# Reordering of the scalar engine's group-0 normalisation work and of the vector engine's absolute-value pass in the masked-adjacency pipeline

A Trainium2 kernel in raw Bass, reviewed for correctness before it was run.

## The reference

~~~python
import numpy as np
import jax
import jax.numpy as jnp
def _softmax(x, axis=-1):
    return jax.nn.softmax(x, axis=axis)
def _gelu(x):
    return jax.nn.gelu(x, approximate=True)
def _silu(x):
    return jax.nn.silu(x)
def _sigmoid(x):
    return jax.nn.sigmoid(x)
def _layernorm(x, axis=-1, eps=1e-05):
    m = jnp.mean(x, axis=axis, keepdims=True)
    v = jnp.var(x, axis=axis, keepdims=True)
    return (x - m) / jnp.sqrt(v + eps)
def _scatter_add(tgt, idx, src, axis=0):
    return tgt.at[idx].add(src)
def _segment_sum(src, seg, n):
    return jax.ops.segment_sum(src, seg, n)
kernel_name = 'mk_adj_preln_d1_adj_r2_cf4238'
def setup_inputs(seed: int=0):
    np.random.seed(seed)
    _w = jnp.asarray
    def _rec_inputs():
        import jax
        import jax.numpy as jnp
        _gk = jax.random.key(seed)
        x = -0.0002037 + 1 * jax.random.normal(jax.random.fold_in(_gk, 1), (5000, 128), jnp.float32)
        _a = jax.random.bernoulli(jax.random.fold_in(_gk, 2), 0.0004, (5000, 5000))
        _a = jnp.logical_or(_a, jnp.swapaxes(_a, -1, -2))
        _a = jnp.logical_or(_a, jnp.eye(5000, dtype=bool))
        _af = _a.astype(jnp.float32)
        adj = _af
        return (x, adj)
    x, adj = _rec_inputs()
    def _L0_gnn_setup():
        import jax, jax.numpy as jnp
        import numpy as np
        N = 5000
        F = 128
        C = 16
        AL = 0.1
        EPS = 1e-12
        key = jax.random.key(seed)
        k1, k2, k3, k4 = jax.random.split(key, 4)
        A = (jax.random.uniform(k1, (N, N)) > 0.99).astype(jnp.float32)
        x = jax.random.normal(k2, (N, F), dtype=jnp.float32)
        h0 = jax.random.normal(k3, (N, F), dtype=jnp.float32)
        labels = jax.random.randint(k4, (N,), 0, C)
        y = jax.nn.one_hot(labels, C, dtype=jnp.float32)
        return {'input': x, 'A': A, 'h0': h0, 'y': y}
    _L0_gnn_all = _L0_gnn_setup()
    _L0_gnn_in = {k: v for k, v in _L0_gnn_all.items() if k in ('h0', 'y')}
    del _L0_gnn_all
    return {'x': x, 'adj': adj, 'L0_gnn_h0': _L0_gnn_in['h0'], 'L0_gnn_y': _L0_gnn_in['y']}
def reference(x, adj, L0_gnn_h0, L0_gnn_y):
    import jax
    import jax.numpy as jnp
    def _L0_gnn_ref(input, A, h0, y):
        import jax, jax.numpy as jnp
        import numpy as np
        N = 5000
        F = 128
        C = 16
        AL = 0.1
        EPS = 1e-12
        adj = A * (y @ y.T)
        row_l1 = jnp.maximum(jnp.sum(jnp.abs(adj), axis=1, keepdims=True), EPS)
        adj = adj / row_l1
        support = adj @ input
        return (1.0 - AL) * support + AL * h0
    h = jnp.maximum(_layernorm(x, axis=-1), 0.0)
    x = x + _L0_gnn_ref(h, adj, L0_gnn_h0, L0_gnn_y)
    return x
_drawn_inputs = setup_inputs
def setup_inputs(seed=0):
    import zlib
    import numpy as np
    out = dict(_drawn_inputs(seed))
    spreads = {}
    factors = {}
    for name, (base, spread) in spreads.items():
        noise = np.random.default_rng([zlib.crc32(name.encode()), seed]).standard_normal(out[name].shape)
        drawn = base * np.exp(spread * noise) if base else spread * noise
        out[name] = jnp.asarray(drawn.astype(out[name].dtype))
    for name, factor in factors.items():
        out[name] = (out[name] * factor).astype(out[name].dtype)
    return out
~~~

## The kernel before

This version passed the check below.

~~~python
from contextlib import ExitStack
import concourse.bass as bass
from concourse import mybir
def build_masked_adjacency(nc, x, adj_t, h0, y, y_t, out, *, N):
    F32, BF16, F16 = mybir.dt.float32, mybir.dt.bfloat16, mybir.dt.float16
    U8, U16, I32 = mybir.dt.uint8, mybir.dt.uint16, mybir.dt.int32
    ALU, ACT, AX = mybir.AluOpType, mybir.ActivationFunctionType, mybir.AxisListType
    P, B, F = x.shape
    C = y.shape[2]
    NB = N // P
    FULL = NB * P
    REM = N - FULL
    assert B == NB + 1
    BANKS = 8
    HALF = BANKS // 2
    GW = BANKS * P
    NG = B // BANKS
    LW = N - (NG - 1) * GW
    ROUND = [4, 3, 3, 3]
    RB = sum(ROUND)
    START = [sum(ROUND[:q]) for q in range(len(ROUND))]
    Q = len(ROUND)
    ROUNDS = NB // RB
    CHUNKS = Q * ROUNDS
    WITH_ABS = (1, 3, 6, 8, 10)
    W = 2 * F + 1
    SCALE = 2048.0
    ALPHA, EPS_L1, EPS_LN = 0.1, 1e-12, 1e-5
    PART = 10
    LAB_N = 500
    RK = 500
    RC = REM * N // RK
    CHECKS = 2 * CHUNKS - len(WITH_ABS)
    BADS = NG * CHECKS + 5
    with ExitStack() as ctx:
        def sb(name, shape, dt):
            return ctx.enter_context(nc.sbuf_tensor(name, shape, dt))
        def sem(name):
            return ctx.enter_context(nc.semaphore(name))
        a_ring = sb("a_ring", [P, RB, GW], F32)
        m_ring = sb("m_ring", [P, RB, GW], BF16)
        x_sb = sb("x_sb", [P, B, F], F32)
        h0_sb = sb("h0_sb", [P, B, F], F32)
        h_full = sb("h_full", [P, 2, PART, F], F32)
        h_sb = sb("h_sb", [P, B, W], F16)
        label_row = sb("label_row", [P, N], BF16)
        scratch = sb("scratch", [P, N], F32)
        junk = [sb(f"junk{n}", [P, max(ROUND) * GW], U8) for n in range(2)]
        m_rem = sb("m_rem", [P, N], BF16)
        a_rem_check = sb("a_rem_check", [RC, RK], F32)
        y_sb = sb("y_sb", [P, B, C], F32)
        class_row = sb("class_row", [P, C], F32)
        class_col = sb("class_col", [C, 1], I32)
        class_w = sb("class_w", [C, P], BF16)
        label_col = sb("label_col", [P, B], F32)
        one_hot_sum = sb("one_hot_sum", [P, B], F32)
        stats = sb("stats", [P, B, 6], F32)
        mean = sb("mean", [P, B], F32)
        shift = sb("shift", [P, B], F32)
        var = sb("var", [P, B], F32)
        tmp = sb("tmp", [P, B], F32)
        root = sb("root", [P, B], F32)
        rstd = sb("rstd", [P, B], F32)
        bad = sb("bad", [P, BADS], F32)
        bad_seen = sb("bad_seen", [P, BADS], F32)
        bad_p = sb("bad_p", [P, 1], F32)
        ones = sb("ones", [P, P], F32)
        flag = sb("flag", [P, 1], I32)
        recip = sb("recip", [P, BANKS], F32)
        l1 = sb("l1", [P, BANKS], F32)
        ps = ctx.enter_context(nc.psum_tensor("ps", [P, BANKS, 512], F32))
        g_adj, g_m, g_abs, g_h, g_rows = (a_ring[:, s, 0:P] for s in range(5))
        g_yi, g_yj = a_ring[0:C, 5, 0:P], a_ring[0:C, 6, 0:P]
        a_rem = scratch[0:REM, :]
        ABS = max(ROUND) * GW // 2
        m_abs = scratch[:, 0:ABS].bitcast(BF16).rearrange("p (s i) -> p s i", i=GW)
        part_sb = scratch[:, ABS:ABS + BANKS * F].rearrange("p (k f) -> p k f", f=F)
        out_sb = scratch[:, ABS + BANKS * F:ABS + 2 * BANKS * F].rearrange("p (k f) -> p k f", f=F)
        y_tmp = h_full[:, 0, 0:B * C // F, :].rearrange("p b f -> p (b f)").rearrange("p (b c) -> p b c", c=C)
        yt_sb = m_ring[0:C, :, :].rearrange("c s i -> c (s i)")[:, 0:2 * N]
        y_loaded, yt_loaded, h0_loaded = sem("y_loaded"), sem("yt_loaded"), sem("h0_loaded")
        x_loaded = [sem(f"x_loaded{n}") for n in range(B // PART)]
        rem_loaded, rem_check_loaded = sem("rem_loaded"), sem("rem_check_loaded")
        a_loaded = [sem(f"a_loaded{q}") for q in range(Q)]
        classes_ready, class_w_ready = sem("classes_ready"), sem("class_w_ready")
        m_rem_cleared, ones_ready = sem("m_rem_cleared"), sem("ones_ready")
        labels_spread, label_row_ready, pool_step = sem("labels_spread"), sem("label_row_ready"), sem("pool_step")
        var_ready, root_ready, affine_ready = sem("var_ready"), sem("root_ready"), sem("affine_ready")
        relu_ready, h_ready = sem("relu_ready"), sem("h_ready")
        rem_masked, masked, abs_ready, abs_used = sem("rem_masked"), sem("masked"), sem("abs_ready"), sem("abs_used")
        checked, m_used, rows_ready = sem("checked"), sem("m_used"), sem("rows_ready")
        out_stored, tail_stored = sem("out_stored"), [sem(f"tail_stored{n}") for n in range(2)]
        dve_step, bad_cleared = sem("dve_step"), sem("bad_cleared")
        base_ready, l1_ready, recip_ready = sem("base_ready"), sem("l1_ready"), sem("recip_ready")
        hi_added = sem("hi_added")
        bad_ready, bad_summed, flag_ready = sem("bad_ready"), sem("bad_summed"), sem("flag_ready")
        g_yi_loaded, g_loaded, g_summed = sem("g_yi_loaded"), sem("g_loaded"), sem("g_summed")
        g_yy_ready, g_m_step, g_m_ready = sem("g_yy_ready"), sem("g_m_step"), sem("g_m_ready")
        g_l1_ready, g_recip_ready, g_base_ready = sem("g_l1_ready"), sem("g_recip_ready"), sem("g_base_ready")
        g_rows_ready, g_stored = sem("g_rows_ready"), sem("g_stored")
        block = ctx.enter_context(nc.Block())
        def checks_before(c):
            return 2 * c - sum(k < c for k in WITH_ABS)
        def value(eng, v):
            return v if isinstance(v, int) else eng.snap(eng.to_reg(v))
        def wait(eng, semaphore, v):
            if not isinstance(v, int) or v > 0:
                eng.wait_ge(semaphore, v)
        def groups(eng, body):
            body(0, GW)
            with eng.Fori(1, NG - 1) as g:
                body(g, GW)
            body(NG - 1, LW)
        def ring_chunks(g):
            return [(r * Q + q, r, q, slice(START[q], START[q] + ROUND[q])) for r in range(ROUNDS) for q in range(Q)]
        def steps_of_block(eng, b, body):
            body(b * B, NB, REM)
            with eng.Fori(0, NB - 1) as t:
                body(b * B + t + 1, t, P)
            body(b * B + NB, NB - 1, P)
        def blocks(eng, body):
            with eng.Fori(0, NB) as b:
                body(b, P)
            body(NB, REM)
        def if_needed(eng, path):
            eng.wait_ge(flag_ready, 1)
            found = eng.value_load(flag[0:1, 0:1], min_val=0, max_val=1)
            with eng.If(found > 0):
                path()
        @block.sync
        def _(sp):
            sp.dma_start(yt_sb.bitcast(F32), y_t[:, :]).then_inc(yt_loaded, 16)
            sp.dma_start(y_sb[:, :, :], y[:, :, :]).then_inc(y_loaded, 16)
            def load_group(g, w):
                for c, r, q, blocks in ring_chunks(g):
                    masked_before = value(sp, g * NB + (r - 1) * RB + blocks.stop)
                    checked_before = value(sp, g * CHECKS + (checks_before(c - Q + 1) if r else checks_before(c - Q + 1 + CHUNKS) - CHECKS))
                    if r or not (isinstance(g, int) and g == 0):
                        sp.wait_ge(masked, masked_before)
                        sp.wait_ge(checked, checked_before)
                    j = (r * RB + blocks.start) * P
                    sp.dma_start(a_ring[:, blocks, 0:w],
                                 adj_t[j:j + ROUND[q] * P, bass.ds(g * GW, w)].rearrange("(b p) i -> p b i", p=P),
                                 ).then_inc(a_loaded[q], 16)
                    if isinstance(g, int) and g == 0 and c == 0:
                        sp.dma_start(a_rem, adj_t[FULL:N, :]).then_inc(rem_loaded, 16)
                        sp.dma_start(a_rem_check[:, :], adj_t[FULL:N, :].rearrange("r (s k) -> (r s) k", k=RK)).then_inc(rem_check_loaded, 16)
                        for n in range(B // PART):
                            bs = slice(n * PART, (n + 1) * PART)
                            sp.dma_start(x_sb[:, bs, :], x[:, bs, :]).then_inc(x_loaded[n], 16)
                    if isinstance(g, int) and g == 0 and c == 2 * Q:
                        sp.dma_start(h0_sb[:, :, :], h0[:, :, :]).then_inc(h0_loaded, 16)
            groups(sp, load_group)
            for n in range(2):
                sp.wait_ge(rows_ready, (NG - 1) * BANKS + (n + 1) * HALF)
                sp.dma_start(out[:, B - BANKS + n * HALF:B - BANKS + (n + 1) * HALF, :],
                             out_sb[:, n * HALF:(n + 1) * HALF, :]).then_inc(tail_stored[n], 16)
            for n in range(2):
                sp.wait_ge(tail_stored[n], 16)
            def general_path():
                sp.wait_ge(out_stored, 16 * (NG - 1))
                sp.sem_inc(g_stored, 16)
                sp.sem_inc(g_summed, 1)
                def load_block(b, w):
                    sp.dma_start(g_yi[:, 0:w], y_t[:, bass.ds(b * P, w)]).then_inc(g_yi_loaded, 16)
                    def load_step(n, t, rows):
                        sp.wait_ge(g_summed, n + 1)
                        sp.dma_start(g_adj[0:rows, 0:w], adj_t[bass.ds(t * P, rows), bass.ds(b * P, w)]).then_inc(g_loaded, 16)
                        sp.dma_start(g_yj[:, 0:rows], y_t[:, bass.ds(t * P, rows)]).then_inc(g_loaded, 16)
                    steps_of_block(sp, b, load_step)
                    sp.wait_ge(g_rows_ready, b + 2)
                    sp.dma_start(out[:, bass.ds(b, 1), :].rearrange("p o f -> p (o f)"), g_rows).then_inc(g_stored, 16)
                blocks(sp, load_block)
                sp.wait_ge(g_stored, 16 * (B + 1))
            if_needed(sp, general_path)
        @block.gpsimd
        def _(pool):
            nc.gpsimd.iota(class_col[:, :], pattern=[[0, 1]], base=1, channel_multiplier=1).then_inc(pool_step, 1)
            pool.wait_ge(pool_step, 1)
            nc.gpsimd.tensor_copy(class_w[:, :], class_col[:, 0:1].to_broadcast([C, P])).then_inc(class_w_ready, 1)
            for c in range(C):
                last = nc.gpsimd.memset(class_row[:, c:c + 1], c + 1.0)
            last.then_inc(classes_ready, 1)
            nc.gpsimd.memset(h_sb[:, :, 2 * F:W], 1.0).then_inc(ones_ready, 1)
            nc.gpsimd.memset(ones[:, :], 1.0).then_inc(ones_ready, 1)
            nc.gpsimd.memset(m_rem[:, :], 0.0).then_inc(m_rem_cleared, 1)
            with pool.Fori(0, NG - 1) as g:
                pool.wait_ge(rows_ready, (g + 1) * BANKS)
                pool.dma_start(out[:, bass.ds(g * BANKS, BANKS), :], out_sb[:, :, :]).then_inc(out_stored, 16)
            pool.wait_ge(out_stored, 16 * (NG - 1))
        @block.scalar
        def _(act):
            for k in range(N // LAB_N):
                act.wait_ge(labels_spread, k + 1)
                nc.scalar.activation(label_row[:, k * LAB_N:(k + 1) * LAB_N], ps[:, k % BANKS, 0:LAB_N],
                                     ACT.Copy).then_inc(label_row_ready, 1)
            def relu_part(n):
                wait(act, h_ready, n - 1)
                for b in range(PART):
                    c = n * PART + b
                    made = nc.scalar.activation(h_full[:, n % 2, b, :], x_sb[:, c, :], ACT.Relu,
                                                bias=shift[:, c:c + 1], scale=rstd[:, c:c + 1])
                made.then_inc(relu_ready, 1)
            def junk_writer(k):
                return k - 1 if k >= 2 else -((CHECKS - 1 - k) % 2)
            act.wait_ge(bad_cleared, 1)
            def check_signs(g, w, k, blocks):
                wait(act, checked, g * CHECKS + junk_writer(k))
                nc.scalar.activation(junk[k % 2][:, 0:(blocks.stop - blocks.start) * w].rearrange("p (b i) -> p b i", i=w),
                                     a_ring[:, blocks, 0:w], ACT.Relu, scale=-1.0,
                                     accum_out=bad[:, bass.ds(g * CHECKS + k, 1)]).then_inc(checked, 1)
            def check_group(g, w):
                for c, r, q, blocks in ring_chunks(g):
                    act.wait_ge(a_loaded[q], 16 * (g * ROUNDS + r + 1))
                    nb = ROUND[q]
                    k = checks_before(c)
                    wait(act, checked, g * CHECKS + junk_writer(k))
                    nc.scalar.activation(junk[k % 2][:, 0:nb * w].rearrange("p (b i) -> p b i", b=nb),
                                         a_ring[:, :, :].bitcast(U16)[:, blocks, 0:2 * w:2], ACT.Copy,
                                         accum_out=bad[:, bass.ds(g * CHECKS + k, 1)]).then_inc(checked, 1)
                    if c not in WITH_ABS:
                        check_signs(g, w, k + 1, blocks)
                    if isinstance(g, int) and g == 0:
                        if c == 0:
                            act.wait_ge(var_ready, 1)
                            nc.scalar.activation(root[:, :], var[:, :], ACT.Sqrt).then_inc(root_ready, 1)
                        elif c <= B // PART:
                            if c == 1:
                                act.wait_ge(affine_ready, 1)
                            relu_part(c - 1)
            groups(act, check_group)
            rb = NG * CHECKS
            act.wait_ge(rem_check_loaded, 16)
            act.wait_ge(checked, rb)
            nc.scalar.activation(junk[0][0:RC, 0:RK], a_rem_check[:, :].bitcast(U16)[:, 0:2 * RK:2], ACT.Copy,
                                 accum_out=bad[0:RC, rb:rb + 1]).then_inc(checked, 1)
            nc.scalar.activation(junk[1][0:RC, 0:RK], a_rem_check[:, :], ACT.Relu, scale=-1.0,
                                 accum_out=bad[0:RC, rb + 1:rb + 2]).then_inc(checked, 1)
        @block.tensor
        def _(pe):
            pe.wait_ge(yt_loaded, 16)
            pe.wait_ge(class_w_ready, 1)
            for k in range(N // LAB_N):
                if k >= BANKS:
                    pe.wait_ge(label_row_ready, k - BANKS + 1)
                nc.tensor.matmul(ps[:, k % BANKS, 0:LAB_N], class_w[:, :],
                                 yt_sb[:, 2 * k * LAB_N + 1:2 * (k + 1) * LAB_N:2],
                                 start=True, stop=True).then_inc(labels_spread, 1)
            pe.wait_ge(label_row_ready, N // LAB_N)
            pe.wait_ge(ones_ready, 2)
            def sum_group(g, w):
                first = isinstance(g, int) and g == 0
                sizes = [min(P, w - P * k) for k in range(BANKS)]
                for c, r, q, blocks in ring_chunks(g):
                    width = W - 1 if c in WITH_ABS else W
                    for s in range(blocks.start, blocks.stop):
                        b = r * RB + s
                        if first and b % PART == 0:
                            pe.wait_ge(h_ready, b // PART + 1)
                        if b == 0:
                            wait(pe, rows_ready, BANKS * g)
                        pe.wait_ge(masked, g * NB + b + 1)
                        for k, m in enumerate(sizes):
                            mm = nc.tensor.matmul(ps[0:m, k, 0:width], m_ring[:, s, k * P:k * P + m],
                                                  h_sb[:, b, 0:width], start=(b == 0), stop=(b == NB - 1))
                        mm.then_inc(m_used, 1)
                    if c in WITH_ABS:
                        pe.wait_ge(abs_ready, g * len(WITH_ABS) + WITH_ABS.index(c) + 1)
                        for s in range(ROUND[q]):
                            for k, m in enumerate(sizes):
                                mm = nc.tensor.matmul(ps[0:m, k, W - 1:W], m_abs[:, s, k * P:k * P + m],
                                                      h_sb[:, 0, W - 1:W], start=False, stop=False)
                        mm.then_inc(abs_used, 1)
                    if c == CHUNKS - 2:
                        if first:
                            pe.wait_ge(rem_masked, 1)
                        for k, m in enumerate(sizes):
                            nc.tensor.matmul(ps[0:m, k, 0:W], m_rem[:, bass.ds(g * GW + k * P, m)], h_sb[:, NB, :],
                                             start=False, stop=False)
            groups(pe, sum_group)
            pe.wait_ge(bad_ready, 1)
            pe.wait_ge(rows_ready, BANKS * NG)
            nc.tensor.matmul(ps[:, 0, 0:1], ones[:, :], bad_p[:, :], start=True, stop=True).then_inc(bad_summed, 1)
            def general_path():
                pe.sem_inc(g_rows_ready, 1)
                def sum_block(b, w):
                    pe.wait_ge(g_yi_loaded, 16 * (b + 1))
                    def sum_step(n, t, rows):
                        first, last = rows == REM, isinstance(t, int) and t == NB - 1
                        pe.wait_ge(g_loaded, 32 * (n + 1))
                        nc.tensor.matmul(ps[:, 0, 0:P], g_yj, g_yi, start=True,
                                         stop=True).then_inc(g_yy_ready, 1)
                        pe.wait_ge(g_m_ready, n + 1)
                        if first:
                            pe.wait_ge(g_rows_ready, b + 1)
                        nc.tensor.matmul(ps[:, 1, 0:F], g_m[0:rows, :], g_h[0:rows, :], start=first, stop=last)
                        nc.tensor.matmul(ps[:, 2, 0:1], g_abs[0:rows, :], ones[0:rows, 0:1], start=first,
                                         stop=last).then_inc(g_summed, 1)
                    steps_of_block(pe, b, sum_step)
                blocks(pe, sum_block)
            if_needed(pe, general_path)
        @block.vector
        def _(dve):
            steps = [0]
            def wait_own(ins):
                steps[0] += 1
                ins.then_inc(dve_step, 1)
                dve.wait_ge(dve_step, steps[0])
            nc.vector.memset(bad[:, :], 0.0).then_inc(bad_cleared, 1)
            dve.wait_ge(bad_cleared, 1)
            dve.wait_ge(y_loaded, 16)
            dve.wait_ge(classes_ready, 1)
            wait_own(nc.vector.tensor_tensor(y_tmp[:, :, :], y_sb[:, :, :],
                                             class_row[:, :].rearrange("p (o c) -> p o c", o=1).to_broadcast([P, B, C]), ALU.mult))
            wait_own(nc.vector.reduce_sum(label_col[:, :], y_tmp[:, :, :], AX.X))
            yb = NG * CHECKS + 2
            nc.vector.scalar_tensor_tensor(y_tmp[:, :, :], y_sb[:, :, :], 1.0, y_sb[:, :, :], ALU.is_equal,
                                           ALU.not_equal, accum_out=bad[:, yb:yb + 1])
            wait_own(nc.vector.reduce_sum(one_hot_sum[:, :], y_sb[:, :, :], AX.X))
            nc.vector.tensor_scalar(tmp[:, 0:NB], one_hot_sum[:, 0:NB], 1.0, 0.0, ALU.not_equal, ALU.add,
                                    accum_out=bad[:, yb + 1:yb + 2])
            wait_own(nc.vector.tensor_scalar(tmp[0:REM, NB:B], one_hot_sum[0:REM, NB:B], 1.0, 0.0, ALU.not_equal, ALU.add,
                                             accum_out=bad[0:REM, yb + 2:yb + 3]))
            def find_variance():
                for b in range(B):
                    if b % PART == 0:
                        dve.wait_ge(x_loaded[b // PART], 16)
                    st = nc.vector.bn_stats(stats[:, b, :], x_sb[:, b, :])
                wait_own(st)
                wait_own(nc.vector.tensor_tensor(mean[:, :], stats[:, :, 1], stats[:, :, 4], ALU.subtract))
                wait_own(nc.vector.tensor_tensor(var[:, :], mean[:, :], mean[:, :], ALU.mult))
                wait_own(nc.vector.scalar_tensor_tensor(var[:, :], var[:, :], F / 4.0, stats[:, :, 2], ALU.mult, ALU.add))
                wait_own(nc.vector.tensor_tensor(var[:, :], var[:, :], stats[:, :, 5], ALU.add))
                nc.vector.tensor_scalar(var[:, :], var[:, :], 1.0 / F, EPS_LN, ALU.mult, ALU.add).then_inc(var_ready, 1)
                wait_own(nc.vector.tensor_tensor(mean[:, :], stats[:, :, 1], stats[:, :, 4], ALU.add))
            def find_affine():
                dve.wait_ge(root_ready, 1)
                wait_own(nc.vector.reciprocal(rstd[:, :], root[:, :]))
                wait_own(nc.vector.tensor_tensor(tmp[:, :], rstd[:, :], rstd[:, :], ALU.mult))
                wait_own(nc.vector.tensor_tensor(tmp[:, :], tmp[:, :], var[:, :], ALU.mult))
                wait_own(nc.vector.tensor_scalar(tmp[:, :], tmp[:, :], -0.5 * SCALE, 1.5 * SCALE, ALU.mult, ALU.add))
                wait_own(nc.vector.tensor_tensor(rstd[:, :], rstd[:, :], tmp[:, :], ALU.mult))
                nc.vector.scalar_tensor_tensor(shift[:, :], mean[:, :], -0.5, rstd[:, :], ALU.mult,
                                               ALU.mult).then_inc(affine_ready, 1)
            def split_part(part):
                bs = slice(part * PART, (part + 1) * PART)
                full = h_full[:, part % 2, :, :]
                dve.wait_ge(relu_ready, part + 1)
                wait_own(nc.vector.tensor_copy(h_sb[:, bs, 0:F], full))
                nc.vector.tensor_tensor(h_sb[:, bs, F:2 * F], full, h_sb[:, bs, 0:F], ALU.subtract).then_inc(h_ready, 1)
            def mask_remainder():
                dve.wait_ge(m_rem_cleared, 1)
                dve.wait_ge(rem_loaded, 16)
                nc.vector.scalar_tensor_tensor(m_rem[0:REM, :], label_row[0:REM, :], label_col[0:REM, NB:B], a_rem,
                                               ALU.is_equal, ALU.mult).then_inc(rem_masked, 1)
            def finish_group(g):
                bs = bass.ds(g * BANKS, BANKS)
                dve.wait_ge(h0_loaded, 16)
                wait(dve, rows_ready, BANKS * g)
                nc.vector.scalar_tensor_tensor(part_sb[:, :, :], h0_sb[:, bs, :], ALPHA, x_sb[:, bs, :], ALU.mult,
                                               ALU.add).then_inc(base_ready, 1)
                dve.wait_ge(m_used, (g + 1) * NB)
                nc.vector.tensor_scalar(l1[:, :], ps[:, :, 2 * F], EPS_L1, SCALE / (1.0 - ALPHA), ALU.max,
                                        ALU.mult).then_inc(l1_ready, 1)
                dve.wait_ge(l1_ready, g + 1)
                nc.vector.reciprocal(recip[:, :], l1[:, :]).then_inc(recip_ready, 1)
                wait(dve, out_stored, 16 * g)
                dve.wait_ge(recip_ready, g + 1)
                dve.wait_ge(base_ready, g + 1)
                for k in range(BANKS):
                    nc.vector.scalar_tensor_tensor(part_sb[:, k, :], ps[:, k, 0:F], recip[:, k:k + 1], part_sb[:, k, :],
                                                   ALU.mult, ALU.add).then_inc(hi_added, 1)
                for k in range(BANKS):
                    dve.wait_ge(hi_added, g * BANKS + k + 1)
                    nc.vector.scalar_tensor_tensor(out_sb[:, k, :], ps[:, k, F:2 * F], recip[:, k:k + 1],
                                                   part_sb[:, k, :], ALU.mult, ALU.add).then_inc(rows_ready, 1)
            def mask_group(g, w):
                first = isinstance(g, int) and g == 0
                labels = label_row[:, bass.ds(g * GW, w)]
                for c, r, q, blocks in ring_chunks(g):
                    dve.wait_ge(a_loaded[q], 16 * (g * ROUNDS + r + 1))
                    for s in range(blocks.start, blocks.stop):
                        b = r * RB + s
                        wait(dve, m_used, g * NB + b - RB + 1)
                        nc.vector.scalar_tensor_tensor(m_ring[:, s, 0:w], labels, label_col[:, b:b + 1],
                                                       a_ring[:, s, 0:w], ALU.is_equal, ALU.mult).then_inc(masked, 1)
                    if c in WITH_ABS:
                        n = g * len(WITH_ABS) + WITH_ABS.index(c)
                        wait(dve, abs_used, n)
                        dve.wait_ge(masked, g * NB + r * RB + blocks.stop)
                        nc.vector.tensor_scalar(m_abs[:, 0:ROUND[q], 0:w].bitcast(U16), m_ring[:, blocks, 0:w].bitcast(U16),
                                                0x7FFF, None, ALU.bitwise_and).then_inc(abs_ready, 1)
                    if first and c == 0:
                        mask_remainder()
                        find_variance()
                    if first and c == 1:
                        find_affine()
                    if first and 2 <= c < 2 + B // PART:
                        split_part(c - 2)
                    if not first and c == 0:
                        finish_group(g - 1)
            dve.wait_ge(label_row_ready, N // LAB_N)
            groups(dve, mask_group)
            finish_group(NG - 1)
            dve.wait_ge(checked, NG * CHECKS + 2)
            wait_own(nc.vector.tensor_scalar(bad_seen[:, :], bad[:, :], 0.0, None, ALU.not_equal))
            nc.vector.reduce_sum(bad_p[:, :], bad_seen[:, :], AX.X).then_inc(bad_ready, 1)
            dve.wait_ge(bad_summed, 1)
            nc.vector.tensor_scalar(flag[:, :], ps[:, 0, 0:1], 0.0, None, ALU.is_gt).then_inc(flag_ready, 1)
            def general_path():
                def mask_block(b, w):
                    def mask_step(n, t, rows):
                        dve.wait_ge(g_yy_ready, n + 1)
                        nc.vector.tensor_tensor(g_m[0:rows, :], g_adj[0:rows, :], ps[0:rows, 0, 0:P], ALU.mult).then_inc(g_m_step, 1)
                        nc.vector.tensor_tensor(g_h[0:rows, :], h_sb[0:rows, bass.ds(t, 1), 0:F].rearrange("p o f -> p (o f)"),
                                                h_sb[0:rows, bass.ds(t, 1), F:2 * F].rearrange("p o f -> p (o f)"), ALU.add)
                        dve.wait_ge(g_m_step, n + 1)
                        nc.vector.scalar_tensor_tensor(g_abs[0:rows, :], g_m[0:rows, :], -1.0, g_m[0:rows, :], ALU.mult, ALU.max).then_inc(g_m_ready, 1)
                    steps_of_block(dve, b, mask_step)
                    dve.wait_ge(g_summed, (b + 1) * B + 1)
                    nc.vector.tensor_scalar(l1[:, 0:1], ps[:, 2, 0:1], EPS_L1, SCALE / (1.0 - ALPHA), ALU.max,
                                            ALU.mult).then_inc(g_l1_ready, 1)
                    dve.wait_ge(g_l1_ready, b + 1)
                    nc.vector.reciprocal(recip[:, 0:1], l1[:, 0:1]).then_inc(g_recip_ready, 1)
                    nc.vector.scalar_tensor_tensor(part_sb[:, 0, :], h0_sb[:, bass.ds(b, 1), :].rearrange("p o f -> p (o f)"),
                                                   ALPHA, x_sb[:, bass.ds(b, 1), :].rearrange("p o f -> p (o f)"),
                                                   ALU.mult, ALU.add).then_inc(g_base_ready, 1)
                    dve.wait_ge(g_base_ready, b + 1)
                    dve.wait_ge(g_recip_ready, b + 1)
                    dve.wait_ge(g_stored, 16 * (b + 1))
                    nc.vector.scalar_tensor_tensor(g_rows[:, :], ps[:, 1, 0:F], recip[:, 0:1],
                                                   part_sb[:, 0, :], ALU.mult, ALU.add).then_inc(g_rows_ready, 1)
                blocks(dve, mask_block)
            if_needed(dve, general_path)
def kernel(x, adj, L0_gnn_h0, L0_gnn_y):
    import numpy as np
    import concourse.bacc as bacc
    from concourse import mybir
    from concourse.bass_utils import run_bass_kernel_spmd
    x, adj, h0, y = (np.asarray(a) for a in (x, adj, L0_gnn_h0, L0_gnn_y))
    n, p = x.shape[0], 128
    blocks = -(-n // p)
    def in_blocks(a):
        full = np.zeros((blocks * p, a.shape[1]), a.dtype)
        full[:n] = a
        return np.ascontiguousarray(full.reshape(blocks, p, -1).transpose(1, 0, 2))
    nc = bacc.Bacc("TRN2", target_bir_lowering=False, num_devices=1)
    arrays = {
        "x": in_blocks(x),
        "adj_t": np.ascontiguousarray(adj.T),
        "h0": in_blocks(h0),
        "y": in_blocks(y),
        "y_t": np.ascontiguousarray(y.T),
    }
    handles = [nc.dram_tensor(name, a.shape, mybir.dt.from_np(a.dtype), kind="ExternalInput").ap()
               for name, a in arrays.items()]
    handles.append(nc.dram_tensor("result", arrays["x"].shape, mybir.dt.float32, kind="ExternalOutput").ap())
    build_masked_adjacency(nc, *handles, N=n)
    got = run_bass_kernel_spmd(nc, [arrays], core_ids=[0])
    return got.results[0]["result"].transpose(1, 0, 2).reshape(blocks * p, -1)[:n]
~~~

## The change

The change removes stalls between the engines. In group 0 the scalar engine now does the square root and the ReLU parts between its two adjacency checks, one chunk later, when their inputs should already be ready. The vector engine now makes the absolute values of a chunk after the first mask of the next chunk, so that the wait for that chunk's last mask is covered by useful work. The arithmetic and the semaphore totals are meant to stay the same.

~~~diff
--- before.py
+++ after.py
@@ -217,18 +217,18 @@
                     wait(act, checked, g * CHECKS + junk_writer(k))
                     nc.scalar.activation(junk[k % 2][:, 0:nb * w].rearrange("p (b i) -> p b i", b=nb),
                                          a_ring[:, :, :].bitcast(U16)[:, blocks, 0:2 * w:2], ACT.Copy,
                                          accum_out=bad[:, bass.ds(g * CHECKS + k, 1)]).then_inc(checked, 1)
+                    if isinstance(g, int) and g == 0:
+                        if c == 1:
+                            act.wait_ge(var_ready, 1)
+                            nc.scalar.activation(root[:, :], var[:, :], ACT.Sqrt).then_inc(root_ready, 1)
+                        if 2 <= c < 2 + B // PART:
+                            if c == 2:
+                                act.wait_ge(affine_ready, 1)
+                            relu_part(c - 2)
                     if c not in WITH_ABS:
                         check_signs(g, w, k + 1, blocks)
-                    if isinstance(g, int) and g == 0:
-                        if c == 0:
-                            act.wait_ge(var_ready, 1)
-                            nc.scalar.activation(root[:, :], var[:, :], ACT.Sqrt).then_inc(root_ready, 1)
-                        elif c <= B // PART:
-                            if c == 1:
-                                act.wait_ge(affine_ready, 1)
-                            relu_part(c - 1)
             groups(act, check_group)
             rb = NG * CHECKS
             act.wait_ge(rem_check_loaded, 16)
             act.wait_ge(checked, rb)
@@ -373,24 +373,30 @@
                 for k in range(BANKS):
                     dve.wait_ge(hi_added, g * BANKS + k + 1)
                     nc.vector.scalar_tensor_tensor(out_sb[:, k, :], ps[:, k, F:2 * F], recip[:, k:k + 1],
                                                    part_sb[:, k, :], ALU.mult, ALU.add).then_inc(rows_ready, 1)
+            def make_abs(g, w, c, place):
+                r, blocks = place
+                n = g * len(WITH_ABS) + WITH_ABS.index(c)
+                wait(dve, abs_used, n)
+                dve.wait_ge(masked, g * NB + r * RB + blocks.stop)
+                nc.vector.tensor_scalar(m_abs[:, 0:blocks.stop - blocks.start, 0:w].bitcast(U16),
+                                        m_ring[:, blocks, 0:w].bitcast(U16), 0x7FFF, None,
+                                        ALU.bitwise_and).then_inc(abs_ready, 1)
             def mask_group(g, w):
                 first = isinstance(g, int) and g == 0
                 labels = label_row[:, bass.ds(g * GW, w)]
+                previous = None
                 for c, r, q, blocks in ring_chunks(g):
                     dve.wait_ge(a_loaded[q], 16 * (g * ROUNDS + r + 1))
                     for s in range(blocks.start, blocks.stop):
                         b = r * RB + s
                         wait(dve, m_used, g * NB + b - RB + 1)
                         nc.vector.scalar_tensor_tensor(m_ring[:, s, 0:w], labels, label_col[:, b:b + 1],
                                                        a_ring[:, s, 0:w], ALU.is_equal, ALU.mult).then_inc(masked, 1)
-                    if c in WITH_ABS:
-                        n = g * len(WITH_ABS) + WITH_ABS.index(c)
-                        wait(dve, abs_used, n)
-                        dve.wait_ge(masked, g * NB + r * RB + blocks.stop)
-                        nc.vector.tensor_scalar(m_abs[:, 0:ROUND[q], 0:w].bitcast(U16), m_ring[:, blocks, 0:w].bitcast(U16),
-                                                0x7FFF, None, ALU.bitwise_and).then_inc(abs_ready, 1)
+                        if s == blocks.start and c - 1 in WITH_ABS:
+                            make_abs(g, w, c - 1, previous)
+                    previous = r, blocks
                     if first and c == 0:
                         mask_remainder()
                         find_variance()
                     if first and c == 1:
~~~

## The check

The check is the build for the chip, then a run in the instruction-level simulator with its race detector on. The run must end, and the outputs must be finite and agree with the reference within bounds. The ways it can end:

A. it passes
B. a data race: two accesses to the same memory (SBUF, PSUM or DRAM) that nothing orders, a PSUM bank conflict among them
C. a semaphore race: a wait that different increments can meet, or an increment or clear that is not ordered with a wait and can change what the wait sees
D. deadlock or hang: instructions wait on each other for ever, whether the build finds the cycle, the simulator stops, or the run times out
E. NaN or inf turns up in an output or on the way
F. wrong values: finite, but they differ from the reference by more than the check allows
G. a read of memory that was never written or still holds another tile's data, or an access out of bounds
H. the build refuses the kernel: no space, an operand or instruction that the hardware rules do not allow, or a check of the builder such as low-precision accumulation
I. the chip stops the program with an error

## The review, before the run

The sizes are NB=39, B=40, RB=13, NG=5, CHUNKS=12 and CHECKS=19. The chunks of a round start at slots 0, 4, 7 and 10.

**Scalar reorder, group 0.** Sqrt at c=1 waits for `var_ready`, which the vector engine gives after chunk 0. `find_affine` at vector c=1 needs only that Sqrt. `relu_part(0..3)` runs at c=2..5 and meets `split_part(0..3)` at the same c. The `h_ready` values there are -1, 0, 1 and 2; the first two emit no wait, and the others are met by earlier chunks. `checked` still counts 19 per group, and `junk_writer` depends on k alone. No cycle.

**Absolute-value counts.** `make_abs` runs for 1, 3, 6, 8 and 10, inside chunks 2, 4, 7, 9 and 11. All five are emitted in every group, and `previous` always holds the right chunk. PE waits for `abs_ready` after chunk c. The one mask now issued before it needs `m_used` only from a block 13 earlier, which PE reaches without that absolute value. No deadlock.

**m_abs.** The write waits for `abs_used` n, so PE has finished with the old contents. The overlap with `a_rem` in `scratch` is closed by the `wait_own` calls in `find_variance`. `part_sb` and `out_sb` lie above column 2048. Safe.

**m_ring against PE.** The wait `wait(dve, m_used, g * NB + b - RB + 1)` covers PE's read of each slot. Safe.

**m_ring against the vector engine's own read.** `make_abs` reads the slots that a mask overwrites four chunks later. `m_used` says nothing about that read, because PE uses the block before it waits for `abs_ready`. What used to order the pair was the `abs_used` wait of the following `make_abs`. The pairs now stand as follows:
- Chunk 1, overwritten at 5: `make_abs(3)` inside chunk 4 waits for `abs_used` of 1. Ordered.
- Chunk 6, overwritten at 10: `make_abs(8)` inside chunk 9. Ordered.
- Chunk 8, overwritten at the next group's 0: `make_abs(10)` inside chunk 11. Ordered.
- Chunk 10, overwritten at the next group's 2: `finish_group` waits for `m_used` of the whole group. Ordered.
- Chunk 3, overwritten at 7: `make_abs(6)` formerly ran at the end of chunk 6. Now it runs after block 23, the first block of chunk 7, has already written slot 10. Slots 11 and 12 remain ordered; slot 10 does not.

The waits between `make_abs(3)` and block 23 for g≥1 do not close it. `m_used` reaches only g·39+11, which is block 10; PE's `abs_ready` wait for chunk 3 comes after block 12. `a_loaded[3]` for chunk 7 rests on `masked` ≥ g·39+13, but `make_abs(3)` follows the 14th mask. `checked` comes from the scalar engine, which in these groups waits for vector work only through the loads, and the loads behind the counted checks rest only on earlier masks. In group 0 `split_part(2)` and `split_part(3)` hide the gap with `wait_own`; from group 1 on nothing does.

Only vector program order remains. The kernel elsewhere does not rely on that. The scalar checks wait for `checked` before rewriting a never-read `junk` buffer. `finish_group` waits for its own `rows_ready` before rewriting `part_sb`. The `reduce_sum` over `y_tmp` is waited for before `y_tmp` is rewritten. The Trainium skill's VectorE page says that the drain between operations is no data-visibility fence, though it measures read-after-write, not this write-after-read. Nine masks lie between the two accesses, so the values would very likely be right; a detector that goes by semaphores would still report slot 10.

**Other points.** PSUM use, start flags, shapes, dtypes and index ranges are unchanged. The general path is untouched. Numerics are identical.

Least trust: the mask write to `m_ring[:, 10, 0:w]` at chunk 7, before `make_abs(6)`. The doubt is whether the detector accepts same-engine write-after-read by program order.

A 0.36, B 0.57, C 0.02, D 0.02, E 0.005, F 0.01, G 0.005, H 0.005, I 0.005.
Forecast: B.

## The result

The version failed with a data race.

~~~text
RaceCondition: Single-core race (core 0)
WRITE(m_ring) without proper synchronization with prior op READ(m_ring) which is DVE instruction #147, but this WRITE is only synchronized with DVE instructions through #145.
Prior Instruction I-2927 : DVE TensorScalarPtr wait:S[masked]>=R[DVE_tmp_2924] out=[dt.uint16@scratch_set:[[10000, 128], [1, 3072]]] in=[dt.uint16@m_ring_set+10240:[[13312, 128], [1, 3072]], 32767] op0=AluOpType.bitwise_and reverse0=False op1=AluOpType.bypass reverse1=False apply_transpose=False is_tensor_scalar_addr=False is_scalar_tensor_tensor=False is_tensor_tensor_scan=False negate_second_output=False  update:S[abs_ready]++1
Current Instruction I-2968 : DVE TensorScalarPtr wait:S[m_used]>=R[DVE_tmp_2965] out=[dt.bfloat16@m_ring_set+10240:[[13312, 128], [1, 1024]]] in=[dt.bfloat16@label_row_set:R[DVE_tmp_2790][[5000, 128], [1, 1024]], dt.float32@label_col_set+23:[[40, 128], [1, 1]], dt.float32@a_ring_set+10240:[[13312, 128], [1, 1024]]] op0=AluOpType.is_equal reverse0=False op1=AluOpType.mult reverse1=False apply_transpose=False is_tensor_scalar_addr=False is_scalar_tensor_tensor=True is_tensor_tensor_scan=False negate_second_output=False  update:S[masked]++1
~~~

## The repair

A later version passed the same check. Against the failing version:

~~~diff
--- before.py
+++ after.py
@@ -388,6 +388,9 @@
                 previous = None
                 for c, r, q, blocks in ring_chunks(g):
                     dve.wait_ge(a_loaded[q], 16 * (g * ROUNDS + r + 1))
+                    if (c - Q) % CHUNKS in WITH_ABS:
+                        held = WITH_ABS.index((c - Q) % CHUNKS) + 1 - (0 if r else len(WITH_ABS))
+                        wait(dve, abs_ready, g * len(WITH_ABS) + held)
                     for s in range(blocks.start, blocks.stop):
                         b = r * RB + s
                         wait(dve, m_used, g * NB + b - RB + 1)
~~~

## Why

The fault lies in where `make_abs` is now called: `if s == blocks.start and c - 1 in WITH_ABS:`. The absolute values of a chunk are made after the first mask of the next chunk, so the waits inside `make_abs` now come after that mask's write.

**Which instructions.** The prior instruction reads `m_ring_set+10240` for 3072 elements. That is slots 10 to 12 of 1024 columns each, so a chunk that starts at slot 10. Of those chunks (3, 7 and 11) only 3 is in `WITH_ABS = (1, 3, 6, 8, 10)`, so this is `make_abs` for chunk 3. The current instruction writes slot 10 with `label_col_set+23`, so it is the mask of block 23, the first block of chunk 7.

**Which trip.** The vector engine issues 7 set-up instructions. Group 0 adds 105: 39 masks, 5 absolute passes, 1 remainder mask, 46 in `find_variance`, 6 in `find_affine` and 8 in `split_part`. That makes 112.

In group 1, chunk 0 is #113 to #116, `finish_group` #117 to #135, and chunk 1 #136 to #138. Block 7 is #139, `make_abs` for chunk 1 is #140, and blocks 8 to 12 are #141 to #145. Block 13 is #146 and `make_abs` for chunk 3 is #147. These are the message's numbers, with g = 1.

**Why only #145.** Before block 23 the vector engine waits `m_used` ≥ 39g + 11. That shows the tensor engine has used block 10, which it does before its `abs_ready` wait for chunk 3. The load of chunk 7 waits `masked` ≥ 39g + 13, and `make_abs` for chunk 3 itself waits for the same value. Both reach block 12, which is #145. The read is #147, two instructions later.

**What ordered it before.** `make_abs` for chunk 6 ran at the end of chunk 6 and waited `abs_used` ≥ 5g + 2. The tensor engine reaches that count only after the `abs_ready` of chunk 3. In the failing version that wait comes after block 23 has been masked, so slots 11 and 12 are still covered and slot 10 is not. In group 0 the `wait_own` calls in `split_part(2)` and `split_part(3)` cover it, which fits the first report being in group 1.

**The repair.** At the start of a chunk whose slots a chunk in `WITH_ABS` read four chunks earlier, the vector engine now waits on `abs_ready`. For c = 7, `held` is 2, so it waits for 5g + 2, the increment attached to the racing read. That read was issued in chunk 4, so the wait can always be met. This adds a true completion edge before the write; it does not hide the access from the check.

The same lines also add waits at c = 5, 10, 0 and 2, for 5g + 1, 5g + 3, 5g − 1 and 5g. By the code those pairs were already ordered, by the `abs_used` wait of a later `make_abs` or by the `m_used` wait of `finish_group`. The single wait at c = 7 should therefore be enough (not run).

The scalar engine's reordering takes no part in the message, and the repair leaves it as it was.

**Not settled.** The tool stopped at the first race, and no run is shown with the wait at c = 7 alone, so whether the other four waits are needed is not tested. What the added waits cost in time is not shown either.

## On a chip

Probably only the checker objects. Both accesses are on the vector engine with nine masks between them, and the Trainium skill describes that engine's queue as strict FIFO and found one intervening operation enough to remove a measured read-after-write hazard. It measured no write-after-read, and this kernel was not run on a chip.

## The review in hindsight

The review was right, down to the slot. The deciding step was to list, for each absolute pass, the chunk that overwrites its slots and the wait that covers it, which left "Slots 11 and 12 remain ordered; slot 10 does not."

It then tried to close the gap with other waits before block 23. It placed `m_used` at block 10 and `masked` at the 13th mask, while `make_abs(3)` follows the 14th. The second of these is the limit behind the tool's "#145". It also predicted that group 0 would be hidden by `wait_own` and that the gap would open from group 1.

The doubt it kept, whether the detector accepts same-engine program order, was narrowed by its own example: the `reduce_sum` over `y_tmp` is waited for before `y_tmp` is rewritten. That is the same kind of pair as the one that failed. There is no real flaw.

## What to carry to other kernels

When an operation is moved later past a write, list every wait it carried: a wait for its own buffer may also have ordered an older read of another buffer. For a ring slot with two readers on different engines, check that the writer waits for both; a counter from one reader need not cover the other. The race detector does not take program order on the vector engine as enough for a write after a read, so such a pair needs a wait, direct or through another engine, or an explicit drain. Check a steady trip as well as the first, because set-up work in the first group can supply waits that later groups lack.
